# A change to a kernel

A Trainium2 kernel in raw Bass. Each change is traced through the code before it is run; then its result is given, and at the end why.

## The inputs

From the reference program:

~~~python
kernel_name = 'mk_conv_seq_d1_conv_nhwc192_r2_188ace'
~~~

The reference program's inputs, by name, type and shape:

~~~text
x: float32 [8, 64, 64, 96]
L0_conv_u_w: float32 [288, 96]
L0_conv_u_b: float32 [288]
L0_conv_v_w: float32 [288, 96]
L0_conv_v_b: float32 [288]
L0_conv_o_w: float32 [96, 288]
L0_conv_o_b: float32 [96]
L0_conv_rpe1_pos_w: float32 [256, 1]
L0_conv_rpe1_pos_b: float32 [256]
L0_conv_rpe1_lw: float32 [3, 256, 256]
L0_conv_rpe1_lb: float32 [3, 256]
L0_conv_rpe1_out_w: float32 [288, 256]
L0_conv_rpe1_out_b: float32 [288]
L0_conv_rpe2_pos_w: float32 [256, 1]
L0_conv_rpe2_pos_b: float32 [256]
L0_conv_rpe2_lw: float32 [3, 256, 256]
L0_conv_rpe2_lb: float32 [3, 256]
L0_conv_rpe2_out_w: float32 [288, 256]
L0_conv_rpe2_out_b: float32 [288]
~~~

## The kernel

This version passes the check below. Parts that the changes do not touch are left out, as marked.

~~~python
import concourse.bass as bass
from concourse import mybir
from contextlib import ExitStack
IMAGES, HEIGHT, WIDTH, E = 8, 64, 64, 96
D = 288
RPE, LAYERS = 256, 3
EPS = 1e-8
TINY = 1e-30
P = 128
NB = 4
STEPS = HEIGHT // 2
HALVES = IMAGES // NB
ALL_STEPS = HALVES * STEPS
KE = E + 1
NCH = D // E
GROUP = 32
GROUPS = D // GROUP
UNIT = 8
GU = GROUP // UNIT
UNITS = D // UNIT
HALF_UNITS = 2 * UNITS
RC = RPE // P
TOK = NB * P
CH = 4
NORMS = (CH, 2)
ROOT_GUESS = 0x1FBD1DF5
LAG_V, LAG_O = 2, 3
def tno_kernel(nc, x, u_wT, u_b, v_wT, v_b, o_wT, o_b, pos_w, pos_b, lwT, lb, out_wT, out_b, out):
    f32, f32r, i32 = mybir.dt.float32, mybir.dt.float32r, mybir.dt.int32
    ALU, ACT, AX = mybir.AluOpType, mybir.ActivationFunctionType, mybir.AxisListType
    ctx = ExitStack()
    with ctx:
        base = -(-nc.sbuf_base // 32) * 32
        def place(name, shape, offset, dtype=f32):
            return nc.alloc_sbuf_tensor_at(name, shape, dtype, offset=base + offset)
        V_BYTES = STEPS * D * NB * 4
        v = place("v", [P, STEPS, D, NB], 0)
        w_raw = place("w_raw", [KE, 2, D], 0)
        x_all = place("x_all", [P, STEPS, NB, E], V_BYTES - STEPS * NB * E * 4)
# ... lines 40 to 56 stand in the diff
        r_ow = place("r_ow", [P, 2, RC, D], R)
        r_pos = place("r_pos", [P, P], R + 4608)
        r_ones = place("r_ones", [P, P], R + 5120)
        r_h = place("r_h", [P, 2, RC, P], R + 5632)
        r_sq = place("r_sq", [P, 2, RC, P], R + 7680)
        r_in = place("r_in", [P, 2, RC, P], R + 9728)
        r_diag = place("r_diag", [P, 2, P], R + 11776)
        r_a = place("r_a", [P, 2, D], R + 12800)
        r_ob = place("r_ob", [1, 2, D], R + 15104)
# ... lines 66 to 79 stand in the diff
        U_BANK = [0, 1, 2]
        Y_BANK = [4, 5, 3]
        X_BANK, O_BANK = 6, 7
        v_dram = nc.dram_tensor("v_dram", (HALVES, STEPS, P, D * NB), f32, kind="Internal").ap()
        y_dram = nc.dram_tensor("y_dram", (HALVES, STEPS, P, D * NB), f32, kind="Internal").ap()
        a_dram = nc.dram_tensor("a_dram", (2, UNITS, P, UNIT), f32, kind="Internal").ap()
        def by_column(dram, half):
            return dram[half].rearrange("t (q k w) m -> k (t q) w m", q=2, k=2)
        def sem(name):
            return ctx.enter_context(nc.semaphore(name))
        x_all_loaded = sem("x_all_loaded")
        weights_loaded, wo_loaded, rpe_loaded = sem("weights_loaded"), sem("wo_loaded"), sem("rpe_loaded")
        zeroed, consts_ready, positions = sem("zeroed"), sem("consts_ready"), sem("positions")
        dve_chain, norm_chain = sem("dve_chain"), sem("norm_chain")
        rpe_squared, rpe_summed, rpe_diag = sem("rpe_squared"), sem("rpe_summed"), sem("rpe_diag")
        rpe_spread, rpe_normed, rpe_layer = sem("rpe_spread"), sem("rpe_normed"), sem("rpe_layer")
        a_ready, a_stored = sem("a_ready"), sem("a_stored")
        xn_loaded, squared, norms_summed, norms_ready = (
            sem("xn_loaded"), sem("squared"), sem("norms_summed"), sem("norms_ready"))
        xa_loaded = [sem(f"xa_loaded{k}") for k in range(2)]
        xb_loaded = [sem(f"xb_loaded{k}") for k in range(CH)]
        x_scaled, x_transposed, xh_ready, xl_ready = (
            sem("x_scaled"), sem("x_transposed"), sem("xh_ready"), sem("xl_ready"))
        x_projected = sem("x_projected")
        rows_set = sem("rows_set")
        v_first = sem("v_first")
        v_ready, v_stored = sem("v_ready"), sem("v_stored")
        u_part, u_ready = sem("u_part"), sem("u_ready")
        ysum_loaded = [sem(f"ysum_loaded{k}") for k in range(2)]
        ysum_ready, y_transposed, g_ready = sem("ysum_ready"), sem("y_transposed"), sem("g_ready")
        o_projected, o_ready = sem("o_projected"), sem("o_ready")
        o_stored = [sem(f"o_stored{k}") for k in range(CH)]
# ... lines 112 to 118 stand in the diff
            engine.wait_ge(semaphore, count)
        def xs_a(half, t):
# ... lines 121 to 141 stand in the diff
            def load_x_all(c):
                wait(sp, x_all_loaded, 16 * c)
                sp.dma_start(x_all[:, CH * c:CH * (c + 1)].rearrange("p s n e -> p s (n e)"),
# ... lines 145 to 148 left out
            sp.dma_start(w_raw[0:E, 0], v_wT).then_inc(weights_loaded, 16)
            sp.dma_start(w_raw[E:KE, 0], v_b).then_inc(weights_loaded, 16)
            sp.dma_start(w_raw[0:E, 1], u_wT).then_inc(weights_loaded, 16)
            sp.dma_start(w_raw[E:KE, 1], u_b).then_inc(weights_loaded, 16)
            load_x_all(1)
            sp.dma_start(r_lb[:], lb).then_inc(rpe_loaded, 16)
# ... lines 155 to 162 left out
            sp.dma_start(wo[E:KE, 0, 0:E], o_b).then_inc(wo_loaded, 16)
            def store_a():
                sp.wait_ge(a_ready, 2)
                for n in range(2):
                    sp.dma_start(a_dram[n].rearrange("u k c -> k u c"),
                                 r_a[:, n].rearrange("p (u c) -> p u c", c=UNIT)).then_inc(a_stored, 16)
            def load_a(t, r):
                sp.wait_ge(x_transposed, xs_a(1, t) - 3)
                sp.dma_start(x_a[:, r % 2].rearrange("p n e -> p (n e)"),
                             x[bass.ds(STEPS + t, 1)].rearrange("s p m -> p (s m)")).then_inc(xa_loaded[r % 2], 16)
            def load_norms(j):
                wait(sp, norms_summed, STEPS // NORMS[0] + j)
                sp.dma_start(x_n[:].rearrange("p (s n) e -> p s (n e)", n=NB),
                             x[bass.ds(STEPS + NORMS[1] * j, NORMS[1])].rearrange("s p m -> p s m")
                             ).then_inc(xn_loaded, 16)
            def store_v(half, t):
# ... lines 179 to 214 stand in the diff
                def store_yh(group, slot, n):
                    sp.wait_ge(conv_out, HALF_UNITS * half + n)
# ... lines 217 to 255 stand in the diff
                                load_norms(2 * c + (r // 2 + 1))
                            if not first or r >= LAG_V:
                                store_v(1, CH * c + (r - LAG_V))
                        if not first or r >= LAG_O:
# ... lines 260 to 268 stand in the diff
            phase_c(1)
            phase_b(1, False)
            for r in range(CH):
                sp.wait_ge(o_stored[r], 16 * HALVES * STEPS // CH)
        @block.gpsimd
        def _(pool):
            nc.gpsimd.memset(ident[:], 0.0).then_inc(zeroed, 1)
# ... lines 276 to 283 left out
            def scale(half, t, source, target):
                factor = rn[:, bass.ds((STEPS * half + t) * NB, NB)].unsqueeze(2).to_broadcast([P, NB, E])
                nc.gpsimd.tensor_tensor(out=target, in0=source, in1=factor, op=ALU.mult).then_inc(x_scaled, 1)
# ... lines 287 to 294 left out
            def square(source, target):
                nc.gpsimd.tensor_tensor(out=target, in0=source, in1=source, op=ALU.mult).then_inc(squared, 1)
            def square_a0(c, r):
                if r == 0:
                    pool.wait_ge(x_all_loaded, 16 * (c + 1))
                    wait(pool, norms_summed, c)
                square(x_all[:, bass.ds(CH * c + r, 1)].rearrange("p s n e -> p (s n) e"),
                       x_sq[:, NB * r:NB * (r + 1)])
            def square_a1(j):
                pool.wait_ge(xn_loaded, 16 * (j + 1))
                square(x_n[:], x_n[:])
            def scale_b(half, t, c, r):
                back = xs_b(half, t) - (3 if half == 0 else 1)
# ... lines 308 to 332 stand in the diff
                        pool.wait_ge(ysum_loaded[r % 2], 16 * (STEPS // 2) * half + 32 * c + (16 * (r // 2) + 16))
                        nc.gpsimd.tensor_tensor(out=ysum[:, r % 2].rearrange("p c n -> p (c n)"),
                                                in0=ysum[:, r % 2].rearrange("p c n -> p (c n)"),
                                                in1=v[:, bass.ds(t, 1)].rearrange("p s c n -> p (s c n)"),
                                                op=ALU.add).then_inc(ysum_ready, 1)
                        if with_a:
                            if r % 2 == 0 and not (last and r == CH - 2):
                                square_a1(2 * c + (r // 2 + 1))
                            scale_a1(t, c, r)
                        if r < CH - 1:
                            scale_b(half, t + 1, c, r + 1)
                        elif not last:
# ... lines 345 to 351 stand in the diff
        @block.scalar
        def _(act):
            def high(xs, r):
                act.wait_ge(x_transposed, xs + 1)
                wait(act, x_projected, xs - 1)
                nc.scalar.copy(xh[0:E, r % 2], ps[0:E, X_BANK]).then_inc(xh_ready, 1)
            def silu_v(half, t, xs):
                for q in range(2):
# ... lines 360 to 363 left out
                    else:
                        act.wait_ge(x_projected, xs + 1)
# ... lines 366 to 369 left out
            def silu_u(half, t, xs):
                for k in range(NCH):
                    if k < NCH - 1:
                        act.wait_ge(u_part, (NCH - 1) * (STEPS * half + t) + (k + 1))
                    else:
                        act.wait_ge(x_projected, xs + 1)
                    wait(act, g_ready, NCH * (STEPS * half + t) - (NCH - 1 - k))
                    nc.scalar.activation(ut[:, k], ps[0:E, U_BANK[k]], ACT.Silu).then_inc(u_ready, 1)
            high(xs_a(0, 0), 0)
            def phase_a(c, first, last):
                for r in range(CH):
                    t = CH * c + r
                    if not (last and r == CH - 1):
                        high(xs_a(0, t + 1), r + 1)
                    silu_v(0, t, xs_a(0, t))
            chunks(act, phase_a)
            def phase_c(half):
                def evacuate(n, u, target):
                    act.wait_ge(conv_done, HALF_UNITS * half + n + 1)
                    nc.scalar.copy(target, ps[:, 2 * u:2 * u + 2].rearrange(
                        "p k (c t n) -> p t (k c) n", c=NB, t=STEPS)).then_inc(conv_out, 1)
                def rows(group, n):
                    for u in range(GU):
# ... lines 393 to 397 left out
            def phase_b(half, with_a):
                high(xs_b(half, 0), 0)
                def body(c, first, last):
                    for r in range(CH):
                        t = CH * c + r
                        more = not (last and r == CH - 1)
                        if with_a:
                            high(xs_a(1, t), 1)
                            silu_u(half, t, xs_b(half, t))
                            if more:
                                high(xs_b(half, t + 1), 0)
                            silu_v(1, t, xs_a(1, t))
                        else:
                            if more:
                                high(xs_b(half, t + 1), r + 1)
                            silu_u(half, t, xs_b(half, t))
                chunks(act, body)
# ... lines 415 to 419 left out
        def _(dve):
            links = [0]
            def link(instruction):
# ... lines 423 to 459 stand in the diff
                            small[k]().then_inc(norm_chain, 1)
# ... lines 461 to 500 stand in the diff
            for n in range(2):
                for c in range(RC):
# ... lines 503 to 518 stand in the diff
                    dve.wait_ge(stage_loaded[u], count)
# ... lines 520 to 526 stand in the diff
                def rows(group, n):
                    for u in range(GU):
                        pair(u, n + u, loads(n))
                def columns(group, slot, n):
                    for u in range(GU):
# ... lines 532 to 540 stand in the diff
                        t = CH * c + r
                        m = STEPS * half + t
                        more = not (last and r == CH - 1)
                        if with_a:
                            low(xs_a(1, t), 1)
                        elif more:
                            low(xs_b(half, t + 1), r + 1)
                        wait(dve, o_projected, m - 1)
                        for k in range(NCH):
                            dve.wait_ge(u_ready, NCH * m + (k + 1))
                            dve.wait_ge(y_transposed, NCH * m + (k + 1))
                            nc.vector.tensor_tensor(out=g[0:E, r % 2, k], in0=ps[0:E, Y_BANK[k]], in1=ut[:, k],
                                                    op=ALU.mult).then_inc(g_ready, 1)
                        if not first or r > 0:
                            add_x(m - 1, (r - 1) % CH)
                        if with_a:
                            if more:
                                low(xs_b(half, t + 1), 0)
                            if not (last and r >= CH - 2):
                                j = 2 * c + (r // 2 + 1)
                                norms(((0, 1), (2,))[r % 2], STEPS + 2 * j, NORMS[1], x_n[:], STEPS // NORMS[0] + j)
                chunks(dve, body)
                add_x(STEPS * half + STEPS - 1, CH - 1)
            def add_x(m, r):
                dve.wait_ge(o_projected, m + 1)
                nc.vector.tensor_tensor(out=x_b[:, r], in0=ps[:, O_BANK].rearrange("p (n e) -> p n e", n=NB)[:, :, 0:E],
                                        in1=x_b[:, r], op=ALU.add).then_inc(o_ready, 1)
# ... lines 568 to 573 left out
        def _(pe):
            def rpe_part(layer, r):
                if r == 0:
# ... lines 577 to 579 left out
                    pe.wait_ge(rpe_squared, layer + 1)
                    for n in range(2):
                        for c in range(RC):
# ... lines 583 to 595 stand in the diff
                            for o in range(RC):
                                for c in range(RC):
                                    last = nc.tensor.matmul(ps[:, 5, (RC * n + o) * P:(RC * n + o + 1) * P],
# ... lines 599 to 605 left out
                    last.then_inc(rpe_layer, 1)
            def transpose_x(xs, tile):
                pe.wait_ge(x_scaled, xs + 1)
                wait(pe, xl_ready, xs)
                for n in range(NB):
                    last = nc.tensor.transpose(ps[0:E, X_BANK, n * P:(n + 1) * P], tile[:, n], ident[:])
                last.then_inc(x_transposed, 1)
# ... lines 613 to 627 left out
            def project_u(half, t, xs, r):
                pe.wait_ge(xl_ready, xs + 1)
                wait(pe, u_ready, NCH * (STEPS * half + t))
                if half == 0:
                    pe.wait_ge(v_ready, 2 * STEPS + 2 * t)
                for k in range(NCH):
                    for s, (xp, wp) in enumerate(SPLIT):
                        last = nc.tensor.matmul(ps[0:E, U_BANK[k]], wu[:, wp, k * E:(k + 1) * E], (xh, xl)[xp][:, r % 2],
                                                start=(s == 0), stop=(s == len(SPLIT) - 1))
                    last.then_inc(u_part if k < NCH - 1 else x_projected, 1)
# ... lines 638 to 648 left out
            def project_out(m, r):
                pe.wait_ge(g_ready, NCH * (m + 1))
                wait(pe, o_ready, m)
# ... lines 652 to 656 left out
                last.then_inc(o_projected, 1)
            pe.wait_ge(consts_ready, 1)
            pe.wait_ge(rows_set, 2)
            transpose_x(xs_a(0, 0), x_a0[:, 0])
            def phase_a(c, first, last):
                for r in range(CH):
                    t = CH * c + r
                    if not (last and r == CH - 1):
                        transpose_x(xs_a(0, t + 1), x_a0[:, (r + 1) % CH])
# ... lines 666 to 677 stand in the diff
                    for j in range(UNIT):
                        last = nc.tensor.matmul(ps[:, 2 * u + j // NB, (j % NB) * P:(j % NB + 1) * P],
                                                toep[:, u, j], operand(j), start=True, stop=True)
# ... lines 681 to 686 stand in the diff
                    pe.wait_ge(vh_loaded[slot], 32 * loads * half + 16 * (group - slot) + 32)
                    for u in range(GU):
                        unit(n + u, u, lambda j: vh[:, slot, :, u * UNIT + j, :])
                groups(pe, rows, columns)
# ... lines 691 to 698 stand in the diff
                        m = STEPS * half + t
                        more = not (last and r == CH - 1)
                        transpose_y(half, t, r)
# ... lines 702 to 714 stand in the diff
            phase_c(0)
            phase_b(0, True)
            phase_c(1)
# ... lines 718 to 747 left out
~~~

## The check

Each version is built for the chip and then run in the instruction-level simulator with its race detector on. The run must end, and the outputs must be finite and agree with the reference within bounds. A version can fail by a data race, a semaphore race, a deadlock, NaN or inf, wrong values, a read of memory that it has not written, or a refusal by the build. The simulator fills memory that was never written with NaN and refuses most reads of bytes that still belong to an earlier tile. The race detector takes semaphore waits and drains, with what follows from them, as order. Queue order serves between TensorE's matmuls and transposes, except in the row-tile case below; on another engine it does not order a compute instruction's write after an earlier compute instruction's read, whatever the distance. It also counts as data races, when nothing orders them, two engines on one PSUM bank and 32-partition quadrant, reads included; two matmuls from different row tiles of one tiling mode into one bank and quadrant; and two Pool instructions in which different Q7 cores both read or both write the same 16 partitions, the cores being counted from each operand's start partition. A wait on an engine's compute instruction covers its earlier compute instructions. Most reads of SBUF or PSUM bytes last written under another tensor's name are refused, padding included.

## Change 1, to the kernel above

~~~diff
--- before.py
+++ after.py
@@ -40,17 +40,17 @@
         HB = STEPS * GROUP * NB * 4
         vh = place("vh", [P, 2, STEPS, GROUP, NB], V_BYTES)
         toep = place("toep", [P, GU, UNIT, P], V_BYTES + 2 * HB)
-        stage = place("stage", [P, 2, 64 * UNIT], V_BYTES + 2 * HB + 16384)
+        stage = [place(f"stage{k}", [P, 64 * UNIT], V_BYTES + 2 * HB + 18432 - 2048 * k) for k in range(2)]
         region_end = V_BYTES + 2 * HB + 16384 + 4096
-        g = place("g", [KE, 2, NCH, TOK], V_BYTES)
-        xh = place("xh", [KE, 2, TOK], V_BYTES + 12288, f32r)
-        xl = place("xl", [KE, 2, TOK], V_BYTES + 16384, f32r)
-        xn_b = place("xn_b", [P, 2, NB, E], V_BYTES + 20480)
-        x_a = place("x_a", [P, 2, NB, E], V_BYTES + 23552)
+        ysum = place("ysum", [P, 2, D, NB], V_BYTES)
+        x_a = place("x_a", [P, 2, NB, E], V_BYTES + 12288)
+        xh = place("xh", [KE, 2, TOK], V_BYTES + 18432, f32r)
+        xl = place("xl", [KE, 2, TOK], V_BYTES + 22528, f32r)
         x_b = place("x_b", [P, CH, NB, E], V_BYTES + 26624)
-        ut = place("ut", [E, NCH, TOK], V_BYTES + 32768)
-        ysum = place("ysum", [P, 2, D, NB], V_BYTES + 38912)
-        x_a0 = place("x_a0", [P, CH, NB, E], V_BYTES + 20480)
+        g = place("g", [KE, 2, NCH, TOK], V_BYTES + 32768)
+        ut = place("ut", [E, NCH, TOK], V_BYTES + 45056)
+        xn_b = [place("xn_b0", [P, NB, E], V_BYTES + 16384), place("xn_b1", [P, NB, E], V_BYTES + 51200)]
+        x_a0 = place("x_a0", [P, CH, NB, E], V_BYTES + 12288)
         x_sq = place("x_sq", [P, CH * NB, E], V_BYTES + 26624)
         r_lw = place("r_lw", [P, 2, LAYERS, RC, RPE], V_BYTES)
         R = V_BYTES + 32768
@@ -66,14 +66,13 @@
         r_posi = place("r_posi", [P, P], R + 17408, i32)
         r_pw = place("r_pw", [P, 2, 2, RC], R + 17920)
         r_lb = place("r_lb", [P, 2, LAYERS, RC], R + 17952)
-        r_tmp = place("r_tmp", [P, 4, 2], R + 18016)
         wv = place("wv", [KE, 2, D], region_end, f32r)
         wu = place("wu", [KE, 2, D], region_end + 2304, f32r)
         wo = place("wo", [KE, NCH, P], region_end + 4608)
         ident = place("ident", [P, P], region_end + 6144)
         rn = place("rn", [P, ALL_STEPS * NB], region_end + 6656)
         x_n = place("x_n", [P, NORMS[1] * NB, E], region_end + 7680)
-        n_tmp = place("n_tmp", [P, 4, CH * NB], region_end + 10752)
+        n_tmp = place("n_tmp", [P, 3, CH * NB + 2], region_end + 10752)
         assert base + region_end + 11008 <= nc.sbuf_usable_end
         ps = ctx.enter_context(nc.psum_tensor("ps", [P, 8, 512], f32))
         V_BANK = [0, 2]
@@ -112,7 +111,8 @@
         stage_loaded = [sem(f"stage_loaded{k}") for k in range(GU)]
         toep_zeroed, toep_ready = sem("toep_zeroed"), sem("toep_ready")
         vh_loaded = [sem(f"vh_loaded{k}") for k in range(2)]
-        conv_done, conv_out, yh_stored = sem("conv_done"), sem("conv_out"), sem("yh_stored")
+        conv_done, conv_out = sem("conv_done"), sem("conv_out")
+        yh_stored = [sem(f"yh_stored{k}") for k in range(2)]
         def wait(engine, semaphore, count):
             if isinstance(count, int) and count <= 0:
                 return
@@ -121,21 +121,30 @@
             return t if half == 0 else STEPS + 1 + 2 * t
         def xs_b(half, t):
             return STEPS + 2 * t if half == 0 else 3 * STEPS + t
-        def chunks(engine, body, alone=1, after=None):
+        def chunks(engine, body, alone=1, after=None, tail=1):
             for c in range(alone):
                 body(c, c == 0, False)
             if after:
                 after()
-            with engine.Fori(alone, STEPS // CH - 1) as c:
+            with engine.Fori(alone, STEPS // CH - tail) as c:
                 body(c, False, False)
-            body(STEPS // CH - 1, False, True)
+            for c in range(STEPS // CH - tail, STEPS // CH):
+                body(c, False, c == STEPS // CH - 1)
+        def row_unit(group):
+            return GU + 2 * GU * (group - 1)
+        def column_unit(group):
+            return 2 * GU + 2 * GU * group
         def groups(engine, row_block, column_block):
             row_block(0, 0)
-            with engine.Fori(0, (GROUPS - 1) // 2) as i:
+            with engine.Fori(0, (GROUPS - 3) // 2) as i:
                 for k in range(2):
                     row_block(2 * i + (k + 1), GU + 2 * GU * (2 * i + k))
                     column_block(2 * i + k, k, 2 * GU + 2 * GU * (2 * i + k))
-            column_block(GROUPS - 1, (GROUPS - 1) % 2, GU + 2 * GU * (GROUPS - 1))
+            row_block(GROUPS - 2, row_unit(GROUPS - 2))
+            column_block(GROUPS - 3, 0, column_unit(GROUPS - 3))
+            column_block(GROUPS - 2, 1, column_unit(GROUPS - 3) + GU)
+            row_block(GROUPS - 1, column_unit(GROUPS - 3) + 2 * GU)
+            column_block(GROUPS - 1, 0, column_unit(GROUPS - 3) + 3 * GU)
         block = ctx.enter_context(nc.Block())
         @block.sync
         def _(sp):
@@ -179,36 +188,39 @@
                 sp.wait_ge(v_ready, 2 * (STEPS * half + t) + 2)
                 sp.dma_start(v_dram[half, bass.ds(t, 1)].rearrange("s p m -> p (s m)"),
                              v[:, bass.ds(t, 1)].rearrange("p s c n -> p (s c n)")).then_inc(v_stored, 16)
-            def load_b(half, t, r, first):
-                if half or not first:
-                    sp.wait_ge(o_stored[r], 16 * (STEPS // CH) * half + t * 4 - 4 * r)
+            def load_xb(half, t, r):
                 sp.dma_start(x_b[:, r].rearrange("p n e -> p (n e)"),
                              x[bass.ds(STEPS * half + t, 1)].rearrange("s p m -> p (s m)")).then_inc(xb_loaded[r], 16)
-                wait(sp, y_transposed, NCH * (STEPS * half + t - 1))
+            def load_ysum(half, t, r):
                 sp.dma_start(ysum[:, r % 2].rearrange("p c n -> p (c n)"),
                              y_dram[half, bass.ds(t, 1)].rearrange("s p m -> p (s m)")).then_inc(ysum_loaded[r % 2], 16)
             def store_out(half, t, r):
                 sp.wait_ge(o_ready, STEPS * half + t + 1)
                 sp.dma_start(out[bass.ds(STEPS * half + t, 1)].rearrange("s p m -> p (s m)"),
                              x_b[:, r].rearrange("p n e -> p (n e)")).then_inc(o_stored[r], 16)
+            def load_toep(half, axis, unit, u, n):
+                e = u % 2
+                wait(sp, toep_ready, 2 * (HALF_UNITS * half + n - GU) + 2)
+                src = a_dram[axis, bass.ds(unit, 1)].rearrange("u k c -> (u k) c")[0:1]
+                runs = bass.AP(src.tensor, src.offset, [[UNIT, 64], [1, 64 * UNIT]])
+                sp.dma_start(stage[u // 2][64 * e:64 * e + 64], runs).then_inc(stage_loaded[u], 16)
+            def toeps(half, axis, group, n, units=range(GU)):
+                for u in units:
+                    load_toep(half, axis, group * GU + u, u, n + u)
+            def after_networks():
+                store_a()
+                sp.wait_ge(a_stored, 32)
+                toeps(0, 0, 0, 0)
             def phase_a(c, first, last):
                 for r in range(CH):
                     store_v(0, CH * c + r)
-            chunks(sp, phase_a, LAYERS + 1, store_a)
+            chunks(sp, phase_a, LAYERS + 2, after_networks)
             load_norms(0)
             def phase_c(half):
-                sp.wait_ge(a_stored, 32)
-                for k in range(CH if half else 0):
-                    sp.wait_ge(o_stored[k], 16 * (STEPS // CH) * half)
-                wait(sp, x_projected, (STEPS * 3) * half)
-                def load_toep(axis, unit, u, n):
-                    e = u % 2
-                    wait(sp, toep_ready, 2 * (HALF_UNITS * half + n - GU) + 2)
-                    src = a_dram[axis, bass.ds(unit, 1)].rearrange("u k c -> (u k) c")[0:1]
-                    runs = bass.AP(src.tensor, src.offset, [[UNIT, 64], [1, 64 * UNIT]])
-                    sp.dma_start(stage[64 * e:64 * e + 64, u // 2], runs).then_inc(stage_loaded[u], 16)
                 def load_vh(group, slot):
                     for k in range(2):
+                        if not (isinstance(group, int) and group < 2):
+                            sp.wait_ge(yh_stored[k], 16 * GROUPS * half + 16 * (group - 1))
                         sp.dma_start(vh[64 * k:64 * k + 64, slot].rearrange("p w c n -> p w (c n)"),
                                      by_column(v_dram, half)[k][:, :, bass.ds(group * (GROUP * NB), GROUP * NB)]
                                      ).then_inc(vh_loaded[slot], 16)
@@ -217,39 +229,55 @@
                     for k in range(2):
                         sp.dma_start(by_column(y_dram, half)[k][:, :, bass.ds(group * (GROUP * NB), GROUP * NB)],
                                      vh[64 * k:64 * k + 64, slot].rearrange("p w c n -> p w (c n)")
-                                     ).then_inc(yh_stored, 16)
-                def toeps(axis, group, n):
-                    for u in range(GU):
-                        load_toep(axis, group * GU + u, u, n + u)
-                toeps(0, 0, 0)
+                                     ).then_inc(yh_stored[k], 16)
+                def all_stored(count):
+                    for k in range(2):
+                        sp.wait_ge(yh_stored[k], 16 * (GROUPS * half + count))
+                toeps(half, 0, 1, GU)
                 sp.wait_ge(v_stored, 16 * STEPS * (half + 1))
+                if half:
+                    for k in range(CH):
+                        sp.wait_ge(o_stored[k], 16 * (STEPS // CH))
+                    sp.wait_ge(x_projected, STEPS * 3)
                 load_vh(0, 0)
-                toeps(0, 1, GU)
                 load_vh(1, 1)
-                toeps(1, 0, 2 * GU)
-                toeps(0, 2, 3 * GU)
-                done = 2 * GROUPS * 16 * half
-                def later(group, slot, last=False):
+                toeps(half, 1, 0, 2 * GU)
+                toeps(half, 0, 2, 3 * GU)
+                def later(group, slot):
                     n = GU + 2 * GU * (group - 1)
-                    toeps(1, group - 1, n + GU)
+                    toeps(half, 1, group - 1, n + GU)
                     store_yh(group - 2, slot, n)
-                    if not last:
-                        toeps(0, group + 1, n + 2 * GU)
-                    sp.wait_ge(yh_stored, done + 32 * (group - 1))
+                    toeps(half, 0, group + 1, n + 2 * GU)
                     load_vh(group, slot)
-                with sp.Fori(0, (GROUPS - 3) // 2) as i:
+                with sp.Fori(0, (GROUPS - 5) // 2) as i:
                     for k in range(2):
                         later(2 * i + (2 + k), k)
-                later(GROUPS - 1, (GROUPS - 1) % 2, True)
-                toeps(1, GROUPS - 1, GU + 2 * GU * (GROUPS - 1))
-                store_yh(GROUPS - 2, (GROUPS - 2) % 2, GU + 2 * GU * (GROUPS - 1))
-                store_yh(GROUPS - 1, (GROUPS - 1) % 2, HALF_UNITS)
-                sp.wait_ge(yh_stored, done + 32 * GROUPS)
+                later(GROUPS - 3, 0)
+                n = row_unit(GROUPS - 2)
+                toeps(half, 1, GROUPS - 3, n + GU)
+                store_yh(GROUPS - 4, 1, n)
+                toeps(half, 1, GROUPS - 2, n + 2 * GU)
+                load_vh(GROUPS - 2, 1)
+                toeps(half, 0, GROUPS - 1, n + 3 * GU)
+                store_yh(GROUPS - 3, 0, n + 2 * GU)
+                toeps(half, 1, GROUPS - 1, n + 4 * GU)
+                load_vh(GROUPS - 1, 0)
+                store_yh(GROUPS - 2, 1, n + 3 * GU)
+                all_stored(GROUPS - 1)
+                for r in range(CH):
+                    load_xb(half, r, r)
+                store_yh(GROUPS - 1, 0, HALF_UNITS)
+                all_stored(GROUPS)
             def phase_b(half, with_a):
                 def body(c, first, last):
                     for r in range(CH):
                         t = CH * c + r
-                        load_b(half, t, r, first)
+                        if not first:
+                            sp.wait_ge(o_stored[r], 16 * (STEPS // CH) * half + 16 * c)
+                            load_xb(half, t, r)
+                        if not first or r >= 2:
+                            sp.wait_ge(y_transposed, NCH * (STEPS * half + t - 1))
+                        load_ysum(half, t, r)
                         if with_a:
                             load_a(t, r)
                             if r % 2 == 0 and not (last and r == CH - 2):
@@ -260,9 +288,14 @@
                             store_out(half, CH * c + (r - LAG_O), (r - LAG_O) % CH)
                 chunks(sp, body)
                 if with_a:
-                    for t in range(STEPS - LAG_V, STEPS):
-                        store_v(1, t)
-                for t in range(STEPS - LAG_O, STEPS):
+                    store_v(1, STEPS - 2)
+                    sp.wait_ge(x_transposed, xs_b(0, STEPS - 1) + 1)
+                    toeps(1, 0, 0, 0, range(2))
+                    store_out(half, STEPS - 3, (STEPS - 3) % CH)
+                    sp.wait_ge(g_ready, NCH * STEPS)
+                    toeps(1, 0, 0, 0, range(2, GU))
+                    store_v(1, STEPS - 1)
+                for t in range(STEPS - LAG_O + with_a, STEPS):
                     store_out(half, t, t % CH)
             phase_c(0)
             phase_b(0, True)
@@ -308,25 +341,39 @@
                 if not (isinstance(t, int) and t < 2):
                     pool.wait_ge(x_transposed, back)
                 pool.wait_ge(xb_loaded[r], 16 * (STEPS // CH) * half + 16 * c + 16)
-                scale(half, t, x_b[:, r], xn_b[:, r % 2])
-            for r in range(CH):
-                square_a0(0, r)
+                scale(half, t, x_b[:, r], xn_b[r % 2][:])
+            for c in range(2):
+                for r in range(CH):
+                    square_a0(c, r)
             def phase_a(c, first, last):
                 for r in range(CH):
                     scale_a0(CH * c + r, c, r)
-                    if not last:
-                        square_a0(c + 1, r)
-            chunks(pool, phase_a)
+                    if not (isinstance(c, int) and c >= STEPS // CH - 2):
+                        square_a0(c + 2, r)
+            chunks(pool, phase_a, tail=2)
+            def zero_toep(half):
+                for u in range(GU):
+                    for k in range(2):
+                        nc.gpsimd.memset(toep[64 * k:64 * k + 64, u, :, 64 - 64 * k:P - 64 * k], 0.0).then_inc(toep_zeroed, 1)
+                        pool.wait_ge(toep_zeroed, 2 * GU * half + 2 * u + k + 1)
+            pool.wait_ge(a_stored, 32)
+            pool.wait_ge(x_scaled, STEPS)
+            zero_toep(0)
             square_a1(0)
-            def zero_toep(half):
+            def phase_b(half, with_a):
                 for k in range(2):
-                    nc.gpsimd.memset(toep[64 * k:64 * k + 64, :, :, 64 - 64 * k:P - 64 * k], 0.0).then_inc(toep_zeroed, 1)
-                    pool.wait_ge(toep_zeroed, 2 * half + k + 1)
-            pool.wait_ge(a_stored, 32)
-            pool.wait_ge(squared, CH * (STEPS // CH) + 1)
-            zero_toep(0)
-            def phase_b(half, with_a):
+                    pool.wait_ge(yh_stored[k], 16 * (GROUPS * half + GROUPS - 1))
+                if half == 0:
+                    pool.wait_ge(squared, CH * (STEPS // CH) + 1)
+                nc.gpsimd.memset(xh[E:KE].bitcast(f32), 1.0).then_inc(rows_set, 1)
+                pool.wait_ge(rows_set, 3 * half + 3)
+                nc.gpsimd.memset(xl[E:KE].bitcast(f32), 0.0).then_inc(rows_set, 1)
+                pool.wait_ge(rows_set, 3 * half + 4)
                 scale_b(half, 0, 0, 0)
+                pool.wait_ge(x_scaled, xs_b(half, 0) + 1)
+                pool.wait_ge(conv_done, HALF_UNITS * (half + 1))
+                nc.gpsimd.memset(g[E:KE, :, 0], 1.0).then_inc(rows_set, 1)
+                pool.wait_ge(rows_set, 3 * half + 5)
                 def body(c, first, last):
                     for r in range(CH):
                         t = CH * c + r
@@ -345,7 +392,7 @@
                             scale_b(half, t + 1, c + 1, 0)
                 chunks(pool, body)
             phase_b(0, True)
-            pool.wait_ge(g_ready, NCH * STEPS)
+            pool.wait_ge(o_projected, STEPS)
             pool.wait_ge(x_scaled, 3 * STEPS)
             zero_toep(1)
             phase_b(1, False)
@@ -423,37 +470,35 @@
                 links[0] += 1
                 instruction.then_inc(dve_chain, 1)
                 dve.wait_ge(dve_chain, links[0])
-            def inverse(target, total, root, inv, source, scale):
-                ts = nc.vector.tensor_scalar
-                steps = [lambda: ts(total, source, scale, None, ALU.mult),
-                         lambda: ts(root.bitcast(i32), total.bitcast(i32), 1, None, ALU.logical_shift_right),
-                         lambda: ts(root.bitcast(i32), root.bitcast(i32), float(ROOT_GUESS), None, ALU.add),
-                         lambda: ts(root, root, 2.0, None, ALU.mult),
-                         lambda: ts(total, total, 2.0, None, ALU.mult)]
+            def inverse(total, root, inv):
+                ts, stt = nc.vector.tensor_scalar, nc.vector.scalar_tensor_tensor
+                steps = [lambda: ts(root.bitcast(i32), total.bitcast(i32), 1, None, ALU.logical_shift_right),
+                         lambda: ts(root.bitcast(i32), root.bitcast(i32), float(ROOT_GUESS), None, ALU.add)]
                 for _ in range(3):
                     steps += [lambda: nc.vector.reciprocal(inv, root),
-                              lambda: nc.vector.tensor_tensor(out=inv, in0=inv, in1=total, op=ALU.mult),
-                              lambda: nc.vector.scalar_tensor_tensor(out=root, in0=root, scalar=0.5, in1=inv,
-                                                                     op0=ALU.mult, op1=ALU.add)]
-                return steps + [lambda: ts(root, root, 0.5, EPS, ALU.mult, ALU.add),
-                                lambda: nc.vector.reciprocal(target, root)]
+                              lambda: stt(out=inv, in0=inv, scalar=0.5, in1=total, op0=ALU.mult, op1=ALU.mult),
+                              lambda: stt(out=root, in0=root, scalar=0.5, in1=inv, op0=ALU.mult, op1=ALU.add)]
+                return steps + [lambda: ts(root, root, EPS, None, ALU.add)]
             dve.wait_ge(weights_loaded, 4 * 16)
             for n, w in enumerate((wv, wu)):
                 link(nc.vector.tensor_copy(w[:, 0], w_raw[:, n]))
                 link(nc.vector.tensor_tensor(out=w[:, 1], in0=w_raw[:, n], in1=w[:, 0].bitcast(f32), op=ALU.subtract))
-            def bias_rows():
-                nc.vector.memset(xh[E:KE].bitcast(f32), 1.0).then_inc(rows_set, 1)
-                nc.vector.memset(xl[E:KE].bitcast(f32), 0.0).then_inc(rows_set, 1)
-            def norms(parts, first_step, steps, x2, batch):
+            def norms(parts, first_step, steps, x2, batch, layer=None):
                 cols = steps * NB
-                total, root, inv = (n_tmp[:, k, 0:cols] for k in range(3))
-                small = inverse(rn[:, bass.ds(first_step * NB, cols)], total, root, inv, total, 1.0 / E)
+                wide = cols if layer is None else cols + 2
+                total, root, inv = (n_tmp[:, k, 0:wide] for k in range(3))
+                small = [lambda: nc.vector.tensor_scalar(total[:, 0:cols], total[:, 0:cols], 1.0 / E, None, ALU.mult)]
+                small += inverse(total, root, inv)
+                small += [lambda: nc.vector.reciprocal(rn[:, bass.ds(first_step * NB, cols)], root[:, 0:cols])]
                 for part in parts:
                     if part == 0:
                         dve.wait_ge(squared, CH * (batch + 1) if steps == CH else batch + (CH - 1) * (STEPS // CH) + 1)
-                        nc.vector.reduce_sum(total, x2, axis=AX.X).then_inc(norms_summed, 1)
+                        nc.vector.reduce_sum(total[:, 0:cols], x2, axis=AX.X).then_inc(norms_summed, 1)
                         dve.wait_ge(norms_summed, batch + 1)
                         continue
+                    if part == 1 and layer is not None:
+                        dve.wait_ge(rpe_summed, layer + 1)
+                        nc.vector.tensor_scalar(total[:, cols:wide], ps[:, 7, 0:2 * P:P], 1.0 / RPE, None, ALU.mult)
                     half_way = len(small) // 2
                     for k in range(half_way * (part - 1), half_way * part):
                         if k < len(small) - 1:
@@ -461,40 +506,38 @@
                             dve.wait_ge(norm_chain, (len(small) - 1) * batch + (k + 1))
                         else:
                             small[k]().then_inc(norms_ready, 1)
-            def rpe_part(layer, r):
-                if r == 0:
-                    nc.vector.tensor_tensor(out=r_sq[:], in0=r_h[:], in1=r_h[:], op=ALU.mult).then_inc(rpe_squared, 1)
-                elif r == 1:
-                    dve.wait_ge(rpe_summed, layer + 1)
-                    for step in inverse(r_tmp[:, 3], r_tmp[:, 0], r_tmp[:, 1], r_tmp[:, 2],
-                                        ps[:, 7, 0:2 * P:P], 1.0 / RPE):
-                        link(step())
-                    for n in range(2):
-                        nc.vector.tensor_scalar(r_diag[:, n], ident[:], r_tmp[:, 3, n:n + 1], None,
-                                                ALU.mult).then_inc(rpe_diag, 1)
-                elif r == 2:
-                    dve.wait_ge(rpe_spread, layer + 1)
-                    for c in range(RC):
-                        nc.vector.scalar_tensor_tensor(out=r_in[:, :, c], in0=r_h[:, :, c], scalar=0.0,
-                                                       in1=ps[:, 4, 0:2 * P].rearrange("p (n k) -> p n k", n=2),
-                                                       op0=ALU.max, op1=ALU.mult).then_inc(rpe_normed, 1)
-                else:
-                    dve.wait_ge(rpe_layer, layer + 1)
-                    for n in range(2):
-                        if layer == LAYERS:
-                            nc.vector.tensor_copy(r_a[:, n], ps[:, 4 + n, 0:D]).then_inc(a_ready, 1)
-                        else:
-                            for c in range(RC):
-                                last = nc.vector.tensor_scalar(
-                                    r_h[:, n, c], ps[:, 5, (RC * n + c) * P:(RC * n + c + 1) * P],
-                                    r_lb[:, n, layer, c:c + 1], None, ALU.add)
-                    if layer < LAYERS:
-                        link(last)
+                    if part == 2 and layer is not None:
+                        link(nc.vector.reciprocal(inv[:, cols:wide], root[:, cols:wide]))
+                        for n in range(2):
+                            nc.vector.tensor_scalar(r_diag[:, n], ident[:], inv[:, cols + n:cols + n + 1], None,
+                                                    ALU.mult).then_inc(rpe_diag, 1)
+            def rpe_square():
+                nc.vector.tensor_tensor(out=r_sq[:], in0=r_h[:], in1=r_h[:], op=ALU.mult).then_inc(rpe_squared, 1)
+            def rpe_norm(layer):
+                dve.wait_ge(rpe_spread, layer + 1)
+                for c in range(RC):
+                    nc.vector.scalar_tensor_tensor(out=r_in[:, :, c], in0=r_h[:, :, c], scalar=0.0,
+                                                   in1=ps[:, 4, 0:2 * P].rearrange("p (n k) -> p n k", n=2),
+                                                   op0=ALU.max, op1=ALU.mult).then_inc(rpe_normed, 1)
+            def rpe_finish(layer):
+                dve.wait_ge(rpe_layer, layer + 1)
+                for n in range(2):
+                    if layer == LAYERS:
+                        nc.vector.tensor_copy(r_a[:, n], ps[:, 4 + n, 0:D]).then_inc(a_ready, 1)
+                    else:
+                        for c in range(RC):
+                            last = nc.vector.tensor_scalar(
+                                r_h[:, n, c], ps[:, 5, (RC * n + c) * P:(RC * n + c + 1) * P],
+                                r_lb[:, n, layer, c:c + 1], None, ALU.add)
+                if layer < LAYERS:
+                    link(last)
+                    rpe_square()
             def low(xs, r):
                 dve.wait_ge(xh_ready, xs + 1)
                 nc.vector.tensor_tensor(out=xl[0:E, r % 2], in0=ps[0:E, X_BANK], in1=xh[0:E, r % 2].bitcast(f32),
                                         op=ALU.subtract).then_inc(xl_ready, 1)
-            bias_rows()
+            nc.vector.memset(xh[E:KE].bitcast(f32), 1.0).then_inc(rows_set, 1)
+            nc.vector.memset(xl[E:KE].bitcast(f32), 0.0).then_inc(rows_set, 1)
             norms((0, 1, 2), 0, CH, x_sq[:], 0)
             dve.wait_ge(rpe_loaded, 9 * 16)
             dve.wait_ge(positions, 2)
@@ -503,16 +546,20 @@
                     last = nc.vector.tensor_scalar(r_h[:, n, c], r_pos[:], r_pw[:, 0, n, c:c + 1],
                                                    r_pw[:, 1, n, c:c + 1], ALU.mult, ALU.add)
             link(last)
+            rpe_square()
             low(xs_a(0, 0), 0)
             def phase_a(c, first, last):
+                networks = isinstance(c, int) and c <= LAYERS
                 for r in range(CH):
                     if not (last and r == CH - 1):
                         low(xs_a(0, CH * c + (r + 1)), r + 1)
                     if not last:
-                        norms(((0,), (1,), (2,), ())[r], CH * (c + 1), CH, x_sq[:], c + 1)
-                    if isinstance(c, int) and c <= LAYERS:
-                        rpe_part(c, r)
-            chunks(dve, phase_a, LAYERS + 1)
+                        norms(((0,), (1,), (2,), ())[r], CH * (c + 1), CH, x_sq[:], c + 1, c if networks else None)
+                    if networks and r == CH - 1:
+                        rpe_norm(c)
+                    if isinstance(c, int) and 0 < c <= LAYERS + 1 and r == 0:
+                        rpe_finish(c - 1)
+            chunks(dve, phase_a, LAYERS + 2)
             def phase_c(half):
                 def pair(u, n, count):
                     e = u % 2
@@ -520,7 +567,7 @@
                     wait(dve, conv_done, HALF_UNITS * half + n - GU + 1)
                     for k in range(2):
                         nc.vector.tensor_copy(toep[64 * k:64 * k + 64, u, :, 64 * k:64 * k + 64],
-                                              stage[64 * e:64 * e + 64, u // 2].rearrange("p (i c) -> p c i", c=UNIT)[:, :, ::-1]
+                                              stage[u // 2][64 * e:64 * e + 64].rearrange("p (i c) -> p c i", c=UNIT)[:, :, ::-1]
                                               ).then_inc(toep_ready, 1)
                 def loads(n):
                     return 16 * (2 * GROUPS * half) + (16 // GU) * n + 16
@@ -532,9 +579,6 @@
                         pair(u, n + u, loads(n))
                 groups(dve, rows, columns)
             def phase_b(half, with_a):
-                dve.wait_ge(yh_stored, 32 * GROUPS * (half + 1))
-                bias_rows()
-                nc.vector.memset(g[E:KE, :, 0], 1.0).then_inc(rows_set, 1)
                 low(xs_b(half, 0), 0)
                 def body(c, first, last):
                     for r in range(CH):
@@ -583,13 +627,13 @@
                             last = nc.tensor.matmul(ps[:, 7, n * P:(n + 1) * P], r_sq[:, n, c], r_ones[:],
                                                     start=(c == 0), stop=(c == RC - 1))
                     last.then_inc(rpe_summed, 1)
-                elif r == 1:
+                elif r == 2:
                     pe.wait_ge(rpe_diag, 2 * (layer + 1))
                     for n in range(2):
                         last = nc.tensor.matmul(ps[:, 4, n * P:(n + 1) * P], r_ones[:], r_diag[:, n],
                                                 start=True, stop=True)
                     last.then_inc(rpe_spread, 1)
-                elif r == 2:
+                elif r == 3:
                     pe.wait_ge(rpe_normed, RC * (layer + 1))
                     for n in range(2):
                         if layer < LAYERS:
@@ -666,12 +710,9 @@
                     project_v(0, t, xs_a(0, t), r)
                     if isinstance(c, int) and c <= LAYERS:
                         rpe_part(c, r)
-            chunks(pe, phase_a, LAYERS + 1)
+            chunks(pe, phase_a, LAYERS + 2)
             def phase_c(half):
                 pe.wait_ge(v_ready, 2 * STEPS * (half + 1))
-                if half:
-                    pe.wait_ge(o_ready, STEPS)
-                pe.wait_ge(toep_zeroed, 2 * (half + 1))
                 def unit(n, u, operand):
                     pe.wait_ge(toep_ready, 2 * (HALF_UNITS * half) + 2 * n + 2)
                     wait(pe, conv_out, HALF_UNITS * half + n - GU + 1)
@@ -681,6 +722,10 @@
                     last.then_inc(conv_done, 1)
                 def rows(group, n):
                     for u in range(GU):
+                        if isinstance(group, int) and group == 0:
+                            pe.wait_ge(toep_zeroed, 2 * GU * half + 2 * u + 2)
+                            if half and u == GU - 1:
+                                pe.wait_ge(o_ready, STEPS)
                         unit(n + u, u, lambda j: v[:, :, bass.ds(group * GROUP + (u * UNIT + j), 1), :])
                 def columns(group, slot, n):
                     loads = -(-GROUPS // 2) if slot == 0 else GROUPS // 2
@@ -691,8 +736,10 @@
             def phase_b(half, with_a):
                 pe.wait_ge(wo_loaded, 2 * 16)
                 pe.wait_ge(conv_out, HALF_UNITS * (half + 1))
-                pe.wait_ge(rows_set, 2 + 3 * (half + 1))
-                transpose_x(xs_b(half, 0), xn_b[:, 0])
+                transpose_x(xs_b(half, 0), xn_b[0])
+                pe.wait_ge(rows_set, 3 * half + 4)
+                project_u(half, 0, xs_b(half, 0), 0)
+                pe.wait_ge(rows_set, 3 * half + 5)
                 def body(c, first, last):
                     for r in range(CH):
                         t = CH * c + r
@@ -702,13 +749,14 @@
                         if with_a:
                             transpose_x(xs_a(1, t), x_a[:, r % 2])
                         elif more:
-                            transpose_x(xs_b(half, t + 1), xn_b[:, (r + 1) % 2])
-                        project_u(half, t, xs_b(half, t), 0 if with_a else r)
+                            transpose_x(xs_b(half, t + 1), xn_b[(r + 1) % 2])
+                        if not (first and r == 0):
+                            project_u(half, t, xs_b(half, t), 0 if with_a else r)
                         if not first or r > 0:
                             project_out(m - 1, r - 1)
                         if with_a:
                             if more:
-                                transpose_x(xs_b(half, t + 1), xn_b[:, (r + 1) % 2])
+                                transpose_x(xs_b(half, t + 1), xn_b[(r + 1) % 2])
                             project_v(1, t, xs_a(1, t), 1)
                 chunks(pe, body)
                 project_out(STEPS * half + STEPS - 1, CH - 1)
~~~

### Trace

1. The diff, in order.
 - Layout: `stage` becomes two tensors; `g`, `xh`, `xl`, `xn_b`, `x_a`, `ut`, `ysum`, `x_a0` move, `r_tmp` goes, and `n_tmp` becomes [P,3,18].
 - Semaphores: `yh_stored` is split in two.
 - `chunks` gains `tail`; `groups` peels the last groups into a new order.
 - SP: `load_b` is split, `load_toep` is hoisted, the first toeps load after the networks, `load_vh` waits on `yh_stored[k]`, and the end of phase B changes.
 - Pool: squares run two chunks ahead (`square_a0(c + 2, r)`, `tail=2`), `zero_toep` goes per unit, and Pool sets the bias rows.
 - DVE: `inverse` is shortened, the network norm is folded into `norms`, and `rpe_part` is split into `rpe_square`, `rpe_norm` and `rpe_finish`.
 - PE: network parts move to r == 2 and r == 3, the `toep_zeroed` wait goes per unit, and `project_u` of step 0 is peeled.

2. Layout in bytes past V_BYTES. `ysum` 0..9216, `x_a` 12288..15360, `xn_b0` 16384..17920, `xh` 18432..22528, `xl` 22528..26624, `x_b` 26624..32768, `g` 32768..45056, `ut` 45056..51200, `xn_b1` 51200..52736. In phase A, `r_lw` 0..12288, `x_a0` 12288..18432, `x_sq` 26624..32768. `stage1` is 49152..51200 and `stage0` 51200..53248, which is exactly `region_end`. `n_tmp` needs 3*18*4 = 216 bytes out of 256. No overlap is found within a phase.

3. `stage1` against the network constants: does the early `toeps(0, 0, 0, 0)` overwrite `r_posi`, `r_pw` or `r_lb` (50176..50768) while they are in use? `store_a` waits `a_ready` 2, which the DVE raises in `rpe_finish(LAYERS)`, after every DVE read of `r_lb` and `r_pw`. The DVE had also waited for `positions`. This closes.

4. `chunks` trips. On Pool, `alone=1, tail=2`: body(0), Fori(1, 6), body(6), body(7). The squares inside cover chunks 2..7: c=0 gives 2, the loop 3..7, and c=6 and c=7 are skipped. With chunks 0 and 1 up front, all 32 squares are issued. On the DVE, PE and SP, `alone=5`: body(0..4), Fori(5, 7), body(7). Totals agree.

5. Start of phase A on Pool, by hand. `for c in range(2): for r in range(CH): square_a0(c, r)`. In `square_a0`, `if r == 0:` waits `x_all_loaded` 16*(c+1) and then `wait(pool, norms_summed, c)`. For c=0 that returns at once, and four squares bring `squared` to 4. For c=1, r=0 it needs `norms_summed` 1.

6. Does the DVE give that 1? Before phase A it runs `norms((0, 1, 2), 0, CH, x_sq[:], 0)`. Part 0 waits `squared` CH*(0+1) = 4, and the `reduce_sum` raises `norms_summed` to 1. So Pool's chunk 1 squares run and `squared` reaches 8. The same call ends with `norms_ready`, so the first scale can go.

7. Pool then enters `phase_a(0)`, r=0: `scale_a0(0, 0, 0)`, whose `scale` raises `x_scaled` by 1. The body of `scale_a0` stands in the omitted lines; its call takes one step index, and the later `pool.wait_ge(x_scaled, STEPS)` agrees with one scale per call over 32 calls. So `x_scaled` is 1. Next comes `square_a0(2, 0)`. r is 0, so it waits `norms_summed` >= 2.

8. Question: who raises `norms_summed` from 1 to 2, and can it get there? Only the `reduce_sum` of part 0 does, for batch 1. That sits in the DVE's `phase_a(0)`, r=0, as `norms(((0,), ...)[0], CH * 1, CH, x_sq[:], 1, 0)`. In front of it in the same body stands `low(xs_a(0, CH * c + (r + 1)), r + 1)`, which is `low(1, 1)`.

9. `low(1, 1)` does `dve.wait_ge(xh_ready, 2)`. `xh_ready` 2 comes from ACT's `high(xs_a(0, 1), 1)`, which does `act.wait_ge(x_transposed, 2)`. The second increment of `x_transposed` comes from PE's `transpose_x(xs_a(0, 1), x_a0[:, 1])`, which does `pe.wait_ge(x_scaled, 2)`. `x_scaled` 2 is raised by `scale_a0(1, 0, 1)` on Pool, which is r=1 and stands behind Pool's wait of step 7.

10. The circle: Pool waits for `norms_summed` 2, the DVE for `xh_ready` 2, ACT for `x_transposed` 2, and PE for `x_scaled` 2, which only Pool's next scale gives. Each engine takes its waits in stream order, so nothing passes around them. Could other increments meet the wait? `norms_summed` is raised nowhere else in the printed lines, and the load side only waits on it. Could PE supply the transpose earlier? Before phase A it issues only `transpose_x(xs_a(0, 0), ...)`.

11. Comparison with the old order, to check the reading. Old Pool in `phase_a(0)` called `square_a0(1, 0)`, which waited `norms_summed` 1, already met by the initial norms. The old chunk c wait was for c+1, given by the DVE in the previous chunk. The new wait is for c+2, given by the DVE in the same chunk after `low(CH * c + 1)`, which needs the scale standing after the wait. The single `x_sq` buffer was not doubled, so the wait was kept while the square moved one chunk earlier.

12. Remaining places, briefly. Network handoff: `rpe_summed` comes from PE at r == 1 and is consumed by DVE norms part 1 at r=1; `rpe_diag` follows at r=2, `rpe_norm` at r=3, and `rpe_finish` in the next chunk's r=0. No cycle appears among the printed lines. `rows_set` runs 2, 3, 4, 5, then 6, 7, 8, matching 3*half + 3..5. `toep_zeroed` gives 8 per half, matching 2*GU*half + 2*u + 2.

13. Weighing. The cycle of steps 7 to 10 lies in the first chunk of phase A, does not depend on timing, and comes before phases B and C. The only omitted link is the body of `scale_a0`, and the counts support one scale per call. The run is forecast to stop with all four compute engines waiting.

Verdict before the run: it deadlocks (chance of passing: 3 in 100).

### Result

The version deadlocked.

~~~text
DeadlockException: Deadlock detected!
simulate(): machine quiescent with 18 timeline(s) still parked — deadlock:
  core 0 I-122: parked on SemWait { wait: SyncWait { sync_type: semaphore, id: 134, ant_name: Some("v_ready"), wait_mode: sem_ge_imm, wait_value: Some(2), wait_reg: None }, receive_overhead_ns: 0 }
  core 0 I-1642: parked on SemWait { wait: SyncWait { sync_type: semaphore, id: 119, ant_name: Some("norms_summed"), wait_mode: sem_ge_imm, wait_value: Some(2), wait_reg: None }, receive_overhead_ns: 35 }
  core 0 I-2267: parked on SemWait { wait: SyncWait { sync_type: semaphore, id: 128, ant_name: Some("x_transposed"), wait_mode: sem_ge_imm, wait_value: Some(2), wait_reg: None }, receive_overhead_ns: 8 }
[cut]
~~~

## Trying a fix

Steps 7 to 10 found it: I-1642 is Pool parked on `norms_summed` 2, and I-2267 is parked on `x_transposed` 2. `square_a0(c + 2, 0)` must follow the r=1 scale, so every chunk's squares move one scale later.

~~~diff
--- before.py
+++ after.py
@@ -349,6 +349,8 @@
                 for r in range(CH):
                     scale_a0(CH * c + r, c, r)
-                    if not (isinstance(c, int) and c >= STEPS // CH - 2):
-                        square_a0(c + 2, r)
+                    if r > 0 and not (isinstance(c, int) and c >= STEPS // CH - 2):
+                        square_a0(c + 2, r - 1)
+                if not (isinstance(c, int) and c >= STEPS // CH - 2):
+                    square_a0(c + 2, CH - 1)
             chunks(pool, phase_a, tail=2)
             def zero_toep(half):
~~~

The scale of step 4c+1 now precedes the wait for `norms_summed` c+2, so `low(4c+1)` and the reduction can run. Each chunk still issues four squares, and the wait still guards the single `x_sq`. All 32 squares still precede the last scale, so `x_scaled` STEPS covers them before `zero_toep(0)`. The main risk is a race or count fault in the moved buffers of later phases, which the deadlock hid; their printed counts agree. Chance of passing: 76 in 100.

The patched version failed with a data race.

~~~text
RaceCondition: Single-core race (core 0)
WRITE(v_49) without proper synchronization with prior op READ(v_49) that updates v_stored to 336, but this WRITE only waited on v_stored >= 320. The prior op is SDMA packets on HWDGE queue of SP (qSPDynamicHW) engines 0,1,2,3,4,5,6,7,8,9,10,11,12,13,14,15 (#49 on engine 0).
Prior Instruction I-191 :  SP DMACopy out=[dt.float32@v_dram_set:R[SP_tmp_183][[1152, 128], [1, 1152]], R64[SP_bcreg1_lo:SP_bcreg1_hi]] in=[dt.float32@v_49_set:R[SP_tmp_189][[36864, 128], [1, 1152]], R64[SP_bcreg1_lo:SP_bcreg1_hi]] queue=qSPDynamicHW mode=Copy oob_is_err=True cce_op=AluOpType.bypass single_packet=False ant_dge_precooked=True  update:S[v_stored]+=16
Current Instruction I-2414 : ACT TensorCopy wait:S[conv_done]>=1 out=[dt.float32@v_49_set:[[36864, 128], [1152, 32], [1, 32]]] in=[dt.float32@ps_set:[[4096, 128], [4, 32], [128, 8], [1, 4]]]  update:S[conv_out]++1
~~~

### A second try, on top of the first

The deadlock is gone and a fault that it hid shows. I-2414, the first copy of `evacuate` into `v`, does not wait for I-191, the store that reads `v` and brings `v_stored` to 336. Before change 1 the first `toeps` followed every `store_v` on SP, so within each ring their writes to `stage` followed those reads. `after_networks` now issues them after five chunks, 20 stores, and 16 * 20 = 320 is all that the chain `stage_loaded`, `toep_ready`, `conv_done` carries to ACT. SP's own wait for all stores comes later and does not reach this copy. Half 1 has the same slip: its first `toeps` precede `store_v(1, STEPS - 1)`. ACT must wait for each half's full count; it is the engine that overwrites `v`, while PE only reads it.

~~~diff
--- before.py
+++ after.py
@@ -434,4 +434,5 @@
             chunks(act, phase_a)
             def phase_c(half):
+                act.wait_ge(v_stored, 16 * STEPS * (half + 1))
                 def evacuate(n, u, target):
                     act.wait_ge(conv_done, HALF_UNITS * half + n + 1)
~~~

With 32 stores per half, the counts are 512 and 1024, so every store of `v` has landed before a row copy overwrites it. The stores need only ACT work that precedes `phase_c`, and SP reaches the last one without any copy of that phase, so no cycle is added. The early loads of `stage` stay. A further race in the moved buffers could still be hidden; the printed waits for `vh`, `stage` and `toep` agree. Chance of passing: 80 in 100.

The patched version passed the check.

The patched version passed in the simulator; it was not run on a chip. Together the patches cure both faults. The first alone left the race, the second was not run alone, and no run reported a race in half 1. `square_a0(c + 2, 0)` no longer precedes the r=1 scale, and row copies wait for all stores of their half. A wait on SP for all 32 stores before `after_networks` loads `stage` could never be met, because SP issues 12 of them after it. "every chunk's squares move one scale later" is false: the r=3 square keeps its place, and the squares of chunks 0 and 1 do not move. "ACT must wait for each half's full count" is too strict: the DVE or PE could take the wait before the work that leads to `conv_done`.

## Why change 1 failed

For the first fault the rule comes from the code: each engine takes its waits in stream order, so a wait must not stand before work that its own count needs. Before the change the count came from the DVE's previous chunk. A chip would hang too, since the Trainium skill's hang guide names an unsatisfiable set of semaphore waits as a cause.

The second fault has another rule. Within one ring a later packet's write follows an earlier packet's read, so a completed load vouches, on the rings that it uses, for the reads of stores queued before it, and not for stores queued after it. That queue position protected `v` without a wait of its own; once the load moved forward, the copies into `v` needed one, on ACT or earlier in the chain that leads to them.

The trace in hindsight. The forecast of a deadlock was right, by the real cause. Steps 7 to 10 decided it, and the message prints the two waits they predicted for Pool and ACT.

The trace named no second fault. Step 3 asked of the early `toeps(0, 0, 0, 0)` only whether they overwrite network constants, not what their old place after the stores of `v` had ordered. Its list of constants is also short: `r_ob`, at 47872..50176, lies partly under `stage1` too. The use of `r_ob` stands in left-out lines, and the passing run reported no fault there.

Step 12 is false in one detail: "`rpe_summed` comes from PE at r == 1". The printed PE code has the squares' sum under `if r == 0:`, with the spread at `elif r == 2:`; the DVE consumes the sum in part 1, at r=1.

Step 2's offsets hold on recount, but "No overlap is found within a phase" does not. At the end of phase B of half 0, `stage0` is loaded over `xn_b1` and `stage1` over `ut`; the waits on `x_transposed` and `g_ready` in front of the loads make that safe. The `rows_set` and `toep_zeroed` counts hold.

Step 7 rested on the left-out body of `scale_a0`, inferred from `pool.wait_ge(x_scaled, STEPS)`; the parked waits for 2 agree with it.

To carry over. When a producer is moved one chunk further ahead while its single buffer stays, recount the wait that frees the buffer at the first trip, and check that the engine giving that count needs nothing issued after the wait. When a load is moved ahead of other transfers in its queue, ask which later writes relied on its old place, and see that a wait orders them.
